# A change to a kernel

A Trainium2 kernel in Tile. Each change is traced through the code before it is run; then its result is given, and at the end why.

## The inputs

From the reference program:

~~~python
kernel_name = 'mk_perceiver_d1_seqx_r2_46bd22'
~~~

The reference program's inputs, by name, type and shape:

~~~text
x: float32 [16, 64, 2048]
ctx_4096: float32 [16, 1601, 2048]
L0_xattn_conv_w: float32 [1, 2, 7]
L0_xattn_bn_gamma: float32 [1]
L0_xattn_bn_beta: float32 [1]
L0_attn_wq: float32 [2048, 2048]
L0_attn_wk: float32 [2048, 512]
L0_attn_wv: float32 [2048, 512]
L0_attn_wo: float32 [2048, 2048]
L0_ffn_gate_w: float32 [8, 2048]
L0_ffn_base_w: float32 [2048, 2048]
L0_ffn_base_b: float32 [2048]
L0_ffn_lora_A: float32 [8, 16, 2048]
L0_ffn_lora_B: float32 [8, 2048, 16]
~~~

## The kernel

This version passes the check below. Lines that stand in the diff are not repeated here, as marked.

~~~python
from contextlib import ExitStack
import numpy as np
import concourse.bass as bass
import concourse.tile as tile
# ... lines 5 to 10 stand in the diff
P = 128
B, S, D = 16, 64, 2048
T = B * S
NC = D // P
# ... lines 15 to 22 stand in the diff
PAD = -3.0e38
C_ID, C_COS, C_SIN, C_MASK, C_SHIFT = 0, 128, 192, 256, 320
N_SHIFT = 390
N_CONST = C_SHIFT + N_SHIFT
def constants():
    c = np.zeros((P, N_CONST), np.float32)
    c[:, C_ID:C_ID + P] = np.eye(P, dtype=np.float32)
    freqs = np.float32(1.0) / np.float32(10000.0) ** (
# ... lines 31 to 44 stand in the diff
    nc = tc.nc
# ... lines 46 to 88 stand in the diff
        nc.scalar.dma_start(out=gsb, in_=gamma.partition_broadcast(P))
        bsb = gp.tile([P, 1], F32, name="bsb")
        nc.scalar.dma_start(out=bsb, in_=beta.partition_broadcast(P))
# ... lines 92 to 98 stand in the diff
                else:
                    nc.vector.scalar_tensor_tensor(
                        band[:, ch, :], shift, w, band[:, ch, :], ALU.mult, ALU.add)
# ... lines 102 to 110 stand in the diff
                    nc.sync.dma_start(out=c[:, :CTX], in_=cT[b, k * P:(k + 1) * P, :])
                    nc.gpsimd.memset(c[:, CTX:], BIG)
                    m8 = tp.tile([P, 4, 8], F32, tag="m8", name=f"m8_{b}_{k}")
                    for r in range(4):
                        nc.vector.max(out=m8[:, r, :], in_=c)
                        nc.vector.match_replace(
                            out=c, in_to_replace=m8[:, r, :], in_values=c, imm_value=GONE)
                    last = tp.tile([P, 72], F32, tag="last", name=f"last_{b}_{k}")
                    nc.scalar.copy(last[:, :S], c[:, :S])
# ... lines 120 to 131 stand in the diff
            v = pooled[:, 1, side, :, :]
            nc.vector.tensor_scalar(v, v, 1.0 / S, S / n, ALU.mult, ALU.mult)
        pz = bank("pz")
        pz4 = pz.rearrange("p (s k b) -> p s k b", s=2, k=NC)
        for ch in range(2):
            nc.tensor.matmul(pz4, band[:, ch, P:2 * P], pooled[:, ch, :, :, :],
                             start=(ch == 0), stop=False)
        for ch in range(2):
            nc.tensor.matmul(pz4[:, :, :NC - 1, :], band[:, ch, :P], pooled[:, ch, :, 1:, :],
# ... lines 141 to 147 stand in the diff
        stat = gp.tile([P, 2, 2], F32, name="stat")
        for what in range(2):
            if what == 0:
                nc.vector.tensor_reduce(part, g2, AX.X, ALU.add)
            else:
                sq = gp.tile([P, 2, NC * B], F32, name="sq")
                for side in range(2):
                    nc.vector.tensor_scalar(
                        g2[:, side, :], g2[:, side, :], stat[:, 0, side:side + 1], None,
                        ALU.subtract)
                nc.vector.tensor_tensor(sq, g2, g2, ALU.mult)
                nc.vector.tensor_reduce(part, sq, AX.X, ALU.add)
            pst = bank(f"pst_{what}")
            nc.tensor.matmul(pst[:, :2], mean_w, part, start=True, stop=True)
            nc.vector.tensor_scalar(stat[:, what, :], pst[:, :2], 1.0 / 16, None, ALU.mult)
        rs = gp.tile([P, 2], F32, name="rs")
        nc.scalar.activation(rs, stat[:, 1, :], AF.Sqrt, bias=eps)
        nc.vector.reciprocal(rs, rs)
        for side in range(2):
            g = g2[:, side, :]
# ... lines 168 to 371 stand in the diff
    import concourse.bacc as bacc
    from concourse.bass_utils import run_bass_kernel_spmd
    a = np.asarray
    ins = {
        "xT": a(x).reshape(T, D).T,
        "cT": a(ctx_4096).transpose(0, 2, 1),
        "cst": constants(),
# ... lines 379 to 388 stand in the diff
        "la": blocks(a(L0_ffn_lora_A).reshape(E * R, D).T)[0],
        "lb": a(L0_ffn_lora_B).transpose(0, 2, 1).reshape(E * R, D),
    }
    nc = bacc.Bacc("TRN2", target_bir_lowering=False, num_devices=1)
    arrays, args = {}, []
    for name, v in ins.items():
        arrays[f"in_{name}_dram"] = v = np.ascontiguousarray(v)
        args.append(nc.dram_tensor(f"in_{name}_dram", v.shape, mybir.dt.from_np(v.dtype),
                                   kind="ExternalInput").ap())
    args.append(nc.dram_tensor("out_0_dram", (D, T), F32, kind="ExternalOutput").ap())
    with tile.TileContext(nc) as tc:
        block_kernel(tc, *args)
    r = run_bass_kernel_spmd(nc, [arrays], core_ids=[0])
    return np.ascontiguousarray(r.results[0]["out_0_dram"].T).reshape(B, S, D)
~~~

## The check

Each version is built for the chip and then run in the instruction-level simulator with its race detector on. The run must end, and the outputs must be finite and agree with the reference within bounds. A version can fail by a data race, a semaphore race, a deadlock, NaN or inf, wrong values, a read of memory that it has not written, or a refusal by the build. The simulator fills memory that was never written with NaN and refuses most reads of bytes that still belong to an earlier tile. Tile gives a tile its slot at its first write; tiles of one tag take their slots in the order in which the code first writes them, while other ready work may be reordered; a deadlock over slots is found when the kernel is built.

## Change 1, to the kernel above

~~~diff
--- before.py
+++ after.py
@@ -5,6 +5,8 @@
 from concourse import mybir
 from concourse._compat import with_exitstack
 F32 = mybir.dt.float32
+F32R = mybir.dt.float32r
+U8 = mybir.dt.uint8
 AF = mybir.ActivationFunctionType
 ALU = mybir.AluOpType
 AX = mybir.AxisListType
@@ -15,8 +17,12 @@
 CTX = 1601
 K_TOP = 38
 HD, NH, NKV = 64, 32, 8
+REPS = NH // NKV
+KP = NKV // 2
 E, R = 8, 16
 HALF = T // 2
+HB = B // 2
+CK = 4
 EPS = 1e-5
 BIG = float(np.finfo(np.float32).max)
 GONE = float(np.finfo(np.float32).min)
@@ -31,14 +37,13 @@
         np.arange(0, HD, 2, dtype=np.float32) / np.float32(HD))
     ang = np.outer(np.arange(S, dtype=np.float32), freqs.astype(np.float32)).astype(np.float32)
     c[:, C_COS:C_COS + S] = np.tile(np.cos(ang).T, (4, 1))
-    c[:, C_SIN:C_SIN + S] = np.tile(np.sin(ang).T, (4, 1))
+    sin = np.sin(ang).T
+    c[:, C_SIN:C_SIN + S] = np.concatenate([-sin, sin, -sin, sin])
     q = np.arange(P)[:, None] % S
     c[:, C_MASK:C_MASK + S] = np.where(np.arange(S)[None, :] > q, np.float32(-1e30), np.float32(0))
     p = np.arange(P)
     c[p, C_SHIFT + p + 131] = 1.0
     return c
-def halves():
-    return [(h, slice(h * HALF, (h + 1) * HALF)) for h in range(2)]
 @with_exitstack
 def block_kernel(ctx: ExitStack, tc: tile.TileContext, xT, cT, cst, cw, gamma, beta,
                  wq, wk, wv, wo, gw, bw, bb, la, lb, outT):
@@ -46,43 +51,31 @@
     PSUM = bass.MemoryType.PSUM
     const = ctx.enter_context(tc.tile_pool(name="const", bufs=1))
     big = ctx.enter_context(tc.tile_pool(name="big", bufs=1))
-    ps = ctx.enter_context(tc.tile_pool(name="ps", bufs=8, space=PSUM))
+    kvp = ctx.enter_context(tc.tile_pool(name="kvp", bufs=1))
+    psj = ctx.enter_context(tc.tile_pool(name="psj", bufs=4, space=PSUM))
+    psa = ctx.enter_context(tc.tile_pool(name="psa", bufs=4, space=PSUM))
     dram = ctx.enter_context(tc.tile_pool(name="dram", bufs=1, space=bass.MemoryType.DRAM))
     def bank(name):
-        return ps.tile([P, 512], F32, tag="ps", name=name)
+        return psa.tile([P, 512], F32, tag="psa", name=name)
+    def jbank(name):
+        return psj.tile([P, 512], F32, tag="psj", name=name)
     mean_w = const.tile([P, P], F32, name="mean_w")
     nc.vector.memset(mean_w, 1.0 / D)
     eps = const.tile([P, 1], F32, name="eps")
     nc.vector.memset(eps, EPS)
-    x1_d = dram.tile([NC, P, T], F32, name="x1_d")
-    def layernorm(pool, dst, src, nm):
-        mean = pool.tile([P, T], F32, tag="ln_mean", name=f"mean_{nm}")
-        rstd = pool.tile([P, T], F32, tag="ln_rstd", name=f"rstd_{nm}")
-        pm = [bank(f"pm_{nm}_{h}") for h, _ in halves()]
-        for k in range(NC):
-            for h, cols in halves():
-                nc.tensor.matmul(pm[h], mean_w, src[:, k, cols], start=(k == 0), stop=(k == NC - 1))
-        for h, cols in halves():
-            nc.scalar.copy(mean[:, cols], pm[h])
-        pv = [bank(f"pv_{nm}_{h}") for h, _ in halves()]
-        for k in range(NC):
-            eng = nc.gpsimd if k % 2 else nc.vector
-            eng.tensor_tensor(dst[:, k, :], src[:, k, :], mean, ALU.subtract)
-            sq = pool.tile([P, T], F32, tag="ln_sq", name=f"sq_{nm}_{k}", bufs=2)
-            nc.scalar.activation(sq, dst[:, k, :], AF.Square)
-            for h, cols in halves():
-                nc.tensor.matmul(pv[h], mean_w, sq[:, cols], start=(k == 0), stop=(k == NC - 1))
-        for h, cols in halves():
-            nc.scalar.activation(rstd[:, cols], pv[h], AF.Sqrt, bias=eps)
-            nc.vector.reciprocal(rstd[:, cols], rstd[:, cols])
-        for k in range(NC):
-            eng = nc.gpsimd if k % 2 else nc.vector
-            eng.tensor_tensor(dst[:, k, :], dst[:, k, :], rstd, ALU.mult)
-    X = big.tile([P, NC, T], F32, tag="A", name="X")
-    F = big.tile([P, NC, T], F32, tag="B", name="F")
+    csb = const.tile([P, C_SHIFT], F32, name="csb")
+    nc.scalar.dma_start(out=csb, in_=cst[:, :C_SHIFT])
+    ident = csb[:, C_ID:C_ID + P]
+    mean0 = const.tile([P, T], F32, name="mean0")
+    std0 = const.tile([P, T], F32, name="std0")
+    rstds = const.tile([P, 2, HALF], F32, name="rstds")
+    gate = const.tile([P, 2, NC, B], F32, name="gate")
+    y_d = [dram.tile([NC, P, HALF], F32, name=f"y_d{h}") for h in range(2)]
+    X = [big.tile([P, NC, HALF], F32, tag=f"half{h}", name=f"X{h}") for h in range(2)]
+    M = kvp.tile([P, 2, NC, HALF], U8, tag="kv", name="M")
     with tc.tile_pool(name="gate", bufs=1) as gp:
-        csb = gp.tile([P, N_CONST], F32, name="csb")
-        nc.scalar.dma_start(out=csb, in_=cst)
+        band_c = gp.tile([P, N_SHIFT], F32, name="band_c")
+        nc.scalar.dma_start(out=band_c, in_=cst[:, C_SHIFT:])
         wsb = gp.tile([P, 14], F32, name="wsb")
         nc.scalar.dma_start(out=wsb, in_=cw.partition_broadcast(P))
         gsb = gp.tile([P, 1], F32, name="gsb")
@@ -92,7 +85,7 @@
         band = gp.tile([P, 2, 3 * P], F32, name="band")
         for ch in range(2):
             for t in range(7):
-                shift = csb[:, C_SHIFT + t:C_SHIFT + t + 3 * P]
+                shift = band_c[:, t:t + 3 * P]
                 w = wsb[:, ch * 7 + t:ch * 7 + t + 1]
                 if t == 0:
                     nc.vector.tensor_scalar(band[:, ch, :], shift, w, None, ALU.mult)
@@ -102,9 +95,30 @@
         pooled = gp.tile([P, 2, 2, NC, B], F32, name="pooled")
         with tc.tile_pool(name="ln1", bufs=1) as lnp, tc.tile_pool(name="top", bufs=2) as tp:
             for k in range(NC):
-                nc.scalar.dma_start(out=X[:, k, :], in_=xT[k * P:(k + 1) * P, :])
-            layernorm(lnp, X, X, "x")
+                for h in range(2):
+                    nc.scalar.dma_start(out=X[h][:, k, :],
+                                        in_=xT[k * P:(k + 1) * P, h * HALF:(h + 1) * HALF])
+            for h in range(2):
+                cols = slice(h * HALF, (h + 1) * HALF)
+                pm = bank(f"pm0_{h}")
+                for k in range(NC):
+                    nc.tensor.matmul(pm, mean_w, X[h][:, k, :], start=(k == 0), stop=(k == NC - 1))
+                nc.scalar.copy(mean0[:, cols], pm)
+                pv = bank(f"pv0_{h}")
+                for k in range(NC):
+                    nc.vector.tensor_tensor(X[h][:, k, :], X[h][:, k, :], mean0[:, cols],
+                                            ALU.subtract)
+                    sq = lnp.tile([P, HALF], F32, tag="sq", name=f"sq0_{h}_{k}", bufs=2)
+                    nc.scalar.activation(sq, X[h][:, k, :], AF.Square)
+                    nc.tensor.matmul(pv, mean_w, sq, start=(k == 0), stop=(k == NC - 1))
+                nc.scalar.activation(std0[:, cols], pv, AF.Sqrt, bias=eps)
+                rstd = lnp.tile([P, HALF], F32, tag="rstd0", name=f"rstd0_{h}")
+                nc.vector.reciprocal(rstd, std0[:, cols])
+                for k in range(NC):
+                    nc.vector.tensor_tensor(X[h][:, k, :], X[h][:, k, :], rstd, ALU.mult)
             for b in range(B):
+                h, b8 = divmod(b, HB)
+                cols = slice(b8 * S, (b8 + 1) * S)
                 sel = tp.tile([P, NC, 72], F32, tag="sel", name=f"sel_{b}")
                 for k in range(NC):
                     c = tp.tile([P, CTX + 2], F32, tag="c", name=f"c_{b}_{k}", bufs=4)
@@ -120,12 +134,14 @@
                     nc.vector.max(out=last[:, S:], in_=c)
                     nc.vector.match_replace(
                         out=sel[:, k, :], in_to_replace=last[:, S:], in_values=last, imm_value=GONE)
-                cols = slice(b * S, (b + 1) * S)
+                Xb = X[h][:, :, cols]
+                nc.vector.tensor_scalar(M[:, h, :, cols], sel[:, :, :S], GONE, None, ALU.is_equal)
+                f = tp.tile([P, NC, S], F32, tag="f", name=f"f_{b}", bufs=1)
                 nc.vector.scalar_tensor_tensor(
-                    F[:, :, cols], sel[:, :, :S], GONE, X[:, :, cols], ALU.is_equal, ALU.mult)
+                    f, sel[:, :, :S], GONE, Xb, ALU.is_equal, ALU.mult)
                 rest = tp.tile([P, NC, S], F32, tag="rest", name=f"rest_{b}", bufs=1)
-                nc.gpsimd.tensor_tensor(rest, X[:, :, cols], F[:, :, cols], ALU.subtract)
-                for side, src in ((0, F[:, :, cols]), (1, rest)):
+                nc.gpsimd.tensor_tensor(rest, Xb, f, ALU.subtract)
+                for side, src in ((0, f), (1, rest)):
                     nc.vector.tensor_reduce(pooled[:, 0, side, :, b], src, AX.X, ALU.max)
                     nc.vector.tensor_reduce(pooled[:, 1, side, :, b], src, AX.X, ALU.add)
         for side, n in ((0, K_TOP), (1, S - K_TOP)):
@@ -141,7 +157,6 @@
                              start=False, stop=False)
             nc.tensor.matmul(pz4[:, :, 1:, :], band[:, ch, 2 * P:], pooled[:, ch, :, :NC - 1, :],
                              start=False, stop=(ch == 1))
-        gate = gp.tile([P, 2, NC, B], F32, name="gate")
         g2 = gate.rearrange("p s k b -> p s (k b)")
         nc.vector.tensor_copy(g2, pz.rearrange("p (s n) -> p s n", s=2))
         part = gp.tile([P, 2], F32, name="part")
@@ -168,204 +183,335 @@
             nc.vector.tensor_scalar(g, g, rs[:, side:side + 1], gsb, ALU.mult, ALU.mult)
             nc.vector.tensor_scalar(g, g, bsb, 0.0, ALU.add, ALU.max)
         nc.scalar.activation(g2, g2, AF.Sigmoid)
-        with tc.tile_pool(name="apply", bufs=2) as ap:
+    nc.vector.tensor_tensor(gate[:, 0], gate[:, 0], gate[:, 1], ALU.subtract)
+    spool = ctx.enter_context(tc.tile_pool(name="spool", bufs=1))
+    wp = ctx.enter_context(tc.tile_pool(name="wp", bufs=3))
+    tp = ctx.enter_context(tc.tile_pool(name="tp", bufs=2))
+    def split(hi, lo, src):
+        nc.scalar.copy(hi, src)
+        nc.vector.tensor_tensor(lo, src, hi.bitcast(F32), ALU.subtract)
+    def weights(src, nm):
+        raw = wp.tile([P, 512], F32, tag="raw", name=f"w_{nm}", bufs=4)
+        nc.sync.dma_start(out=raw, in_=src)
+        hi = wp.tile([P, 512], F32R, tag="hi", name=f"wh_{nm}")
+        lo = wp.tile([P, 512], F32R, tag="lo", name=f"wl_{nm}")
+        split(hi, lo, raw)
+        return hi, lo
+    def product(out, w, x, start, stop):
+        nc.tensor.matmul(out, w[0], x[0], start=start, stop=False)
+        nc.tensor.matmul(out, w[0], x[1], start=False, stop=False)
+        nc.tensor.matmul(out, w[1], x[0], start=False, stop=stop)
+    def operand(h, nm):
+        return tuple(spool.tile([P, NC, HALF], F32R, tag=f"s{i}", name=f"s{i}_{nm}{h}")
+                     for i in range(2))
+    def project(wsrc, xs, nm, last=True):
+        out = jbank(f"pp_{nm}")
+        for c in range(NC // CK):
+            hi, lo = weights(wsrc[:, c * 512:(c + 1) * 512], f"{nm}_{c}")
+            for i in range(CK):
+                k = c * CK + i
+                cols = slice(i * P, (i + 1) * P)
+                product(out, (hi[:, cols], lo[:, cols]), (xs[0][:, k, :], xs[1][:, k, :]),
+                        k == 0, last and k == NC - 1)
+        return out
+    def mixed(h):
+        cols = slice(h * HALF, (h + 1) * HALF)
+        if h == 0:
+            pm, pv = bank(f"pm1_{h}"), bank(f"pv1_{h}")
+        acc = [tp.tile([P, HALF], F32, tag=f"acc{i}", name=f"acc{i}_{h}", bufs=1) for i in range(2)] if h else None
+        for k in range(NC):
+            u = tp.tile([P, HALF], F32, tag="ta", name=f"u_{h}_{k}")
+            for b in range(HB):
+                bc = slice(b * S, (b + 1) * S)
+                g1, g0 = (gate[:, s, k, h * HB + b:h * HB + b + 1] for s in range(2))
+                if b < 4:
+                    nc.scalar.activation(u[:, bc], M[:, h, k, bc], AF.Identity, bias=g0, scale=g1)
+                else:
+                    nc.vector.tensor_scalar(u[:, bc], M[:, h, k, bc], g1, g0, ALU.mult, ALU.add)
+            nc.vector.tensor_tensor(u, u, std0[:, cols], ALU.add)
+            x = X[h][:, k, :]
+            nc.vector.tensor_tensor(x, x, u, ALU.mult)
+            sq = tp.tile([P, HALF], F32, tag="tb", name=f"sq1_{h}_{k}")
+            nc.scalar.activation(sq, x, AF.Square)
+            if h == 0:
+                nc.tensor.matmul(pm, mean_w, x, start=(k == 0), stop=(k == NC - 1))
+                nc.tensor.matmul(pv, mean_w, sq, start=(k == 0), stop=(k == NC - 1))
+            elif k == 0:
+                nc.gpsimd.tensor_copy(acc[0], x)
+                nc.gpsimd.tensor_copy(acc[1], sq)
+            else:
+                nc.gpsimd.tensor_tensor(acc[0], acc[0], x, ALU.add)
+                nc.vector.tensor_tensor(acc[1], acc[1], sq, ALU.add)
+        return (pm, pv) if h == 0 else acc
+    def moments(h, sums):
+        cols = slice(h * HALF, (h + 1) * HALF)
+        if h:
+            pm, pv = bank(f"pm1_{h}"), bank(f"pv1_{h}")
+            nc.tensor.matmul(pm, mean_w, sums[0], start=True, stop=True)
+            nc.tensor.matmul(pv, mean_w, sums[1], start=True, stop=True)
+        else:
+            pm, pv = sums
+        mean, rstd = std0[:, cols], rstds[:, h, :]
+        nc.scalar.copy(mean, pm)
+        t = tp.tile([P, HALF], F32, tag="ta", name=f"m2_{h}")
+        nc.vector.tensor_tensor(t, mean, mean, ALU.mult)
+        nc.vector.tensor_tensor(t, pv, t, ALU.subtract)
+        nc.scalar.activation(t, t, AF.Sqrt, bias=eps)
+        nc.vector.reciprocal(rstd, t)
+        nc.vector.tensor_tensor(mean0[:, cols], mean0[:, cols], mean, ALU.add)
+    def normed(h):
+        for k in range(NC):
+            x = X[h][:, k, :]
+            nc.vector.tensor_tensor(x, x, std0[:, h * HALF:(h + 1) * HALF], ALU.subtract)
+            nc.scalar.dma_start(out=y_d[h][k], in_=x)
+            nc.vector.tensor_tensor(x, x, rstds[:, h, :], ALU.mult)
+    def split_half(src, xs):
+        for k in range(NC):
+            split(xs[0][:, k, :], xs[1][:, k, :], src[:, k, :])
+    def split_heads(Q, xs):
+        for k in range(NC):
+            src = grouped(Q)[:, k // REPS, k % REPS // 2, :, k % 2, :]
+            split(*(v[:, k, :].rearrange("p (b s) -> p b s", s=S) for v in xs), src)
+    cosb, sinb = (csb[:, c:c + S].unsqueeze(1).to_broadcast([P, HB, S]) for c in (C_COS, C_SIN))
+    maskb = csb[:, C_MASK:C_MASK + S].unsqueeze(1).to_broadcast([P, HB, S])
+    def rotated(dst, p, nm):
+        sw = tp.tile([P, HALF], F32, tag="ta", name=f"sw_{nm}")
+        for i in range(4):
+            j = i ^ 1
+            nc.scalar.copy(sw[32 * i:32 * i + 32, :], p[32 * j:32 * j + 32, :])
+        t = tp.tile([P, HALF], F32, tag="tb", name=f"t_{nm}")
+        t, p, sw = (v.rearrange("p (b s) -> p b s", s=S) for v in (t, p, sw))
+        nc.vector.tensor_tensor(t, p, cosb, ALU.mult)
+        nc.gpsimd.tensor_tensor(sw, sw, sinb, ALU.mult)
+        nc.vector.tensor_tensor(dst, t, sw, ALU.add)
+    def keys_values(h, xs, both):
+        KV = kvp.tile([P, 2, 4, HALF], F32, tag="kv", name=f"KV{h}")
+        V, KT = KV[:, 0], KV[:, 1]
+        steps = [(0, 1)] if both else [(0,), (1,)]
+        for step in steps:
+            pk = [jbank(f"pk{h}_{m}") for m in range(4)] if 1 in step else None
+            pv = [(bank if both else jbank)(f"pv{h}_{m}") for m in range(4)] if 0 in step else None
             for k in range(NC):
-                xl = ap.tile([P, T], F32, tag="xl", name=f"xl_{k}", bufs=3)
-                nc.sync.dma_start(out=xl, in_=xT[k * P:(k + 1) * P, :])
-                rest = ap.tile([P, B, S], F32, tag="rest", name=f"rest2_{k}")
-                t = ap.tile([P, B, S], F32, tag="t", name=f"t_{k}")
-                x3 = X[:, k, :].rearrange("p (b c) -> p b c", b=B)
-                f3 = F[:, k, :].rearrange("p (b c) -> p b c", b=B)
-                ga = [gate[:, s, k, :].unsqueeze(2).to_broadcast([P, B, S]) for s in range(2)]
-                nc.gpsimd.tensor_tensor(rest, x3, f3, ALU.subtract)
-                nc.vector.tensor_tensor(t, f3, ga[0], ALU.mult)
-                nc.gpsimd.tensor_tensor(rest, rest, ga[1], ALU.mult)
-                nc.vector.tensor_tensor(t, t, rest, ALU.add)
-                nc.vector.tensor_tensor(x3, t, xl.rearrange("p (b c) -> p b c", b=B), ALU.add)
-                nc.sync.dma_start(out=x1_d[k], in_=X[:, k, :])
-    with tc.tile_pool(name="ln2", bufs=1) as lnp:
-        layernorm(lnp, X, X, "x1")
-    csb = const.tile([P, C_SHIFT], F32, name="csb2")
-    nc.scalar.dma_start(out=csb, in_=cst[:, :C_SHIFT])
-    ident = csb[:, C_ID:C_ID + P]
-    wp = ctx.enter_context(tc.tile_pool(name="wp", bufs=3))
-    def weights(src, nm):
-        w = wp.tile([P, NC, P], F32, tag="w", name=f"w_{nm}")
-        nc.sync.dma_start(out=w, in_=src.rearrange("p (k c) -> p k c", k=NC))
-        return w
-    def project(w, src, nm):
-        out = [bank(f"pp_{nm}_{h}") for h, _ in halves()]
-        for k in range(NC):
-            for h, cols in halves():
-                nc.tensor.matmul(out[h], w[:, k, :], src[:, k, cols],
-                                 start=(k == 0), stop=(k == NC - 1))
-        return out
-    with tc.tile_pool(name="kv", bufs=1) as kvp:
-        V = kvp.tile([P, T // P, NKV * HD], F32, name="V")
-        KT = kvp.tile([P, 4, T], F32, name="KT")
-        QT = big.tile([P, NC * T], F32, tag="B", name="QT")
-        Q7 = QT.rearrange("p (g z y b r s) -> p g z y b r s", g=2, z=2, y=2, b=B, r=2)
-        with tc.tile_pool(name="rope", bufs=2) as rp:
+                x = xs[0][:, k, :], xs[1][:, k, :]
+                first, last = k == 0, k == NC - 1
+                if pk:
+                    w = weights(wk[k], f"k{h}_{k}")
+                    for m in range(4):
+                        cols = slice(m * P, (m + 1) * P)
+                        product(pk[m], [v[:, cols] for v in w], x, first, last)
+                if pv:
+                    w = weights(wv[k], f"v{h}_{k}")
+                    for m in range(4):
+                        cols = slice(m * P, (m + 1) * P)
+                        product(pv[m], [v[:, cols] for v in x], w, first, last)
             for m in range(4):
-                w = weights(wv[m], f"v{m}")
-                for t4 in range(2):
-                    pvv = bank(f"pvv_{m}_{t4}").rearrange("p (t c) -> p t c", t=4)
-                    for t in range(4):
-                        tt = t4 * 4 + t
-                        for k in range(NC):
-                            nc.tensor.matmul(pvv[:, t, :], X[:, k, tt * P:(tt + 1) * P], w[:, k, :],
-                                             start=(k == 0), stop=(k == NC - 1))
-                    nc.scalar.copy(V[:, t4 * 4:t4 * 4 + 4, m * P:(m + 1) * P], pvv)
-            cos, sin = (csb[:, c:c + S].unsqueeze(1).to_broadcast([P, B // 2, S])
-                        for c in (C_COS, C_SIN))
-            def rotated(dst, i, wsrc, nm):
-                w = [weights(wsrc[i + z], f"{nm}{i + z}") for z in range(2)]
-                pr, pi = (project(w[z], X, f"{nm}{i + z}") for z in range(2))
-                for h, cols in halves():
-                    re, im = (v[h].rearrange("p (b s) -> p b s", s=S) for v in (pr, pi))
-                    for z, (a, b, op) in enumerate(((cos, sin, ALU.subtract), (sin, cos, ALU.add))):
-                        ta = rp.tile([P, B // 2, S], F32, tag="ta", name=f"ta_{nm}_{i}_{h}_{z}")
-                        tb = rp.tile([P, B // 2, S], F32, tag="tb", name=f"tb_{nm}_{i}_{h}_{z}")
-                        nc.vector.tensor_tensor(ta, re, a, ALU.mult)
-                        nc.vector.tensor_tensor(tb, im, b, ALU.mult)
-                        nc.gpsimd.tensor_tensor(
-                            dst[z][:, h * (B // 2):(h + 1) * (B // 2), :], ta, tb, op)
-            for i in range(0, 4, 2):
-                rotated([KT[:, i + z, :].rearrange("p (b s) -> p b s", s=S) for z in range(2)],
-                        i, wk, "k")
-            for i in range(0, NC, 2):
-                g, r = divmod(i // 2, 4)
-                rotated([Q7[:, g, z, r // 2, :, r % 2, :] for z in range(2)], i, wq, "q")
-        O = big.tile([P, NC, T], F32, tag="A", name="O")
-        O6 = O.rearrange("p t (h b e s) -> p t h b e s", h=2, e=2, s=S)
-        mask = csb[:, C_MASK:C_MASK + S].unsqueeze(1).to_broadcast([P, B // 2, S])
-        with tc.tile_pool(name="att", bufs=2) as at:
-            for h in range(2):
-                for kv in range(NKV):
-                    g, j = divmod(kv, 4)
-                    rows = slice(32 * j, 32 * j + 32)
-                    for r2 in range(2):
-                        nm = f"{h}_{kv}_{r2}"
-                        psc = bank(f"psc_{nm}").rearrange("p (b s) -> p b s", s=S)
-                        for i in range(B // 2):
-                            b = h * (B // 2) + i
-                            tok = slice(b * S, (b + 1) * S)
-                            for z in range(2):
-                                nc.tensor.matmul(
-                                    psc[:, i, :], Q7[rows, g, z, r2, b].rearrange("p r s -> p (r s)"),
-                                    KT[rows, 2 * g + z, tok], start=(z == 0), stop=(z == 1))
-                        sc = at.tile([P, B // 2, S], F32, tag="sc", name=f"sc_{nm}")
-                        nc.vector.tensor_tensor(sc, psc, mask, ALU.add)
-                        mx = at.tile([P, B // 2], F32, tag="mx", name=f"mx_{nm}")
-                        nc.vector.tensor_reduce(mx, sc, AX.X, ALU.max)
-                        nc.gpsimd.tensor_tensor(
-                            sc, sc, mx.unsqueeze(2).to_broadcast([P, B // 2, S]), ALU.subtract)
-                        nc.scalar.activation(sc, sc, AF.Exp, scale=1.0 / 8)
-                        sm = at.tile([P, B // 2], F32, tag="sm", name=f"sm_{nm}")
-                        nc.vector.tensor_reduce(sm, sc, AX.X, ALU.add)
-                        nc.vector.reciprocal(sm, sm)
-                        nc.gpsimd.tensor_tensor(
-                            sc, sc, sm.unsqueeze(2).to_broadcast([P, B // 2, S]), ALU.mult)
-                        ppt = bank(f"ppt_{nm}").rearrange("p (b n) -> p b n", n=P)
-                        for i in range(4):
-                            nc.tensor.transpose(
-                                ppt[:, i, :], sc[:, 2 * i:2 * i + 2, :].rearrange("p b s -> p (b s)"),
-                                ident)
-                        pt = at.tile([P, 4, P], F32, tag="pt", name=f"pt_{nm}")
-                        nc.scalar.copy(pt, ppt)
-                        for e in range(2):
-                            er = slice(64 * e, 64 * e + 64)
-                            po = bank(f"po_{nm}_{e}")[:, :4 * S].rearrange("p (b s) -> p b s", s=S)
-                            for i in range(4):
-                                for q in range(2):
-                                    nc.tensor.matmul(
-                                        po[64 * q:64 * q + 64, i, :],
-                                        V[er, h * 4 + i, kv * HD:(kv + 1) * HD],
-                                        pt[er, i, q * S:(q + 1) * S], start=True, stop=True)
-                            dst = O6[:, 2 * kv + r2, h, :, e, :]
-                            if e:
-                                nc.scalar.copy(dst, po)
-                            else:
-                                nc.vector.tensor_copy(dst, po)
-    X2 = big.tile([P, NC, T], F32, tag="B", name="X2")
-    with tc.tile_pool(name="oproj", bufs=3) as op:
-        for m in range(NC):
-            w = weights(wo[m], f"o{m}")
-            xl = op.tile([P, T], F32, tag="xl", name=f"x1l_{m}")
-            nc.scalar.dma_start(out=xl, in_=x1_d[m])
-            acc = project(w, O, f"o{m}")
-            for h, cols in halves():
-                nc.vector.tensor_tensor(X2[:, m, cols], acc[h], xl[:, cols], ALU.add)
-    XN = big.tile([P, NC, T], F32, tag="A", name="XN")
-    with tc.tile_pool(name="ln3", bufs=1) as lnp:
-        layernorm(lnp, XN, X2, "x2")
-    with tc.tile_pool(name="ffn", bufs=1) as fp:
-        LB = fp.tile([P, D], F32, name="LB")
-        nc.scalar.dma_start(out=LB, in_=lb)
-        GW = fp.tile([P, NC, E], F32, name="GW")
-        nc.scalar.dma_start(out=GW, in_=gw.rearrange("p (k e) -> p k e", k=NC))
-        BB = fp.tile([P, NC], F32, name="BB")
-        nc.scalar.dma_start(out=BB, in_=bb)
-        NT = T // P
-        pg = bank("pg")[:, :NT * E].rearrange("p (t e) -> p t e", e=E)
+                if pk:
+                    rotated(KT[:, m, :].rearrange("p (b s) -> p b s", s=S), pk[m], f"k{h}_{m}")
+                if pv:
+                    nc.scalar.copy(V[:, m, :], pv[m])
+        return V, KT
+    def grouped(Q):
+        return Q.rearrange("p k t -> p (k t)").rearrange(
+            "p (k y b r s) -> p k y b r s", k=KP, y=2, b=HB, r=2)
+    def queries(h, xs, kp, Q):
+        for r in range(REPS):
+            p = project(wq[kp * REPS + r], xs, f"q{h}_{kp}_{r}")
+            rotated(grouped(Q)[:, kp, r // 2, :, r % 2, :], p, f"q{h}_{kp}_{r}")
+    def attention(h, kp, Q, V, KT):
+        pt = tp.tile([P, 2, 4, 2, P], F32, tag="pt", name=f"pt{h}_{kp}", bufs=1)
+        for e in range(2):
+            er = slice(64 * e, 64 * e + 64)
+            for y in range(2):
+                nm = f"{h}_{kp}_{e}_{y}"
+                psc = bank(f"psc_{nm}").rearrange("p (b s) -> p b s", s=S)
+                for b in range(HB):
+                    tok = slice(b * S, (b + 1) * S)
+                    nc.tensor.matmul(
+                        psc[:, b, :], grouped(Q)[er, kp, y, b].rearrange("p r s -> p (r s)"),
+                        KT[er, kp, tok], start=True, stop=True)
+                sc = tp.tile([P, HB, S], F32, tag="sc", name=f"sc_{nm}")
+                nc.vector.tensor_tensor(sc, psc, maskb, ALU.add)
+                mx = tp.tile([P, HB], F32, tag="mx", name=f"mx_{nm}")
+                nc.vector.tensor_reduce(mx, sc, AX.X, ALU.max)
+                nc.vector.tensor_tensor(
+                    sc, sc, mx.unsqueeze(2).to_broadcast([P, HB, S]), ALU.subtract)
+                nc.scalar.activation(sc, sc, AF.Exp, scale=1.0 / 8)
+                sm = tp.tile([P, HB], F32, tag="sm", name=f"sm_{nm}")
+                nc.vector.tensor_reduce(sm, sc, AX.X, ALU.add)
+                nc.vector.reciprocal(sm, sm)
+                nc.gpsimd.tensor_tensor(
+                    sc, sc, sm.unsqueeze(2).to_broadcast([P, HB, S]), ALU.mult)
+                ppt = bank(f"ppt_{nm}").rearrange("p (b n) -> p b n", n=P)
+                for i in range(4):
+                    nc.tensor.transpose(
+                        ppt[:, i, :], sc[:, 2 * i:2 * i + 2, :].rearrange("p b s -> p (b s)"),
+                        ident)
+                nc.scalar.copy(pt[:, e, :, y, :], ppt)
+        for i in range(4):
+            po = bank(f"po{h}_{kp}_{i}").rearrange("p (b n) -> p b n", b=2)
+            for e in range(2):
+                for b2 in range(2):
+                    br = slice(64 * b2, 64 * b2 + 64)
+                    kv = 2 * kp + e
+                    nc.tensor.matmul(po[64 * e:64 * e + 64, b2, :],
+                                     V[br, i, kv * HD:(kv + 1) * HD], pt[br, e, i, :, :],
+                                     start=True, stop=True)
+            for y in range(2):
+                dst = grouped(Q)[:, kp, y, 2 * i:2 * i + 2]
+                nc.scalar.copy(dst.rearrange("p b r s -> p b (r s)"), po[:, :, y * P:(y + 1) * P])
+    def oproj(h, xs, m, X2):
+        yl = tp.tile([P, HALF], F32, tag="ta", name=f"yl{h}_{m}")
+        nc.scalar.dma_start(out=yl, in_=y_d[h][m])
+        p = project(wo[m], xs, f"o{h}_{m}")
+        nc.vector.tensor_tensor(X2[:, m, :], p, yl, ALU.add)
+    def norm3(h, X2):
+        cols = slice(h * HALF, (h + 1) * HALF)
+        mean, rstd = std0[:, cols], rstds[:, h, :]
+        acc = tp.tile([P, HALF], F32, tag="acc0", name=f"acc3_{h}", bufs=1)
+        for k in range(NC):
+            if k == 0:
+                nc.vector.tensor_copy(acc, X2[:, k, :])
+            else:
+                nc.vector.tensor_tensor(acc, acc, X2[:, k, :], ALU.add)
+        pm = bank(f"pm3_{h}")
+        nc.tensor.matmul(pm, mean_w, acc, start=True, stop=True)
+        nc.scalar.copy(mean, pm)
+        nc.vector.tensor_tensor(mean0[:, cols], mean0[:, cols], mean, ALU.add)
+        acc = tp.tile([P, HALF], F32, tag="acc1", name=f"acc4_{h}", bufs=1)
+        for k in range(NC):
+            x = X2[:, k, :]
+            nc.vector.tensor_tensor(x, x, mean, ALU.subtract)
+            if k == 0:
+                nc.scalar.activation(acc, x, AF.Square)
+            else:
+                sq = tp.tile([P, HALF], F32, tag="tb", name=f"sq3_{h}_{k}")
+                nc.scalar.activation(sq, x, AF.Square)
+                nc.vector.tensor_tensor(acc, acc, sq, ALU.add)
+        pv = bank(f"pv3_{h}")
+        nc.tensor.matmul(pv, mean_w, acc, start=True, stop=True)
+        nc.scalar.activation(rstd, pv, AF.Sqrt, bias=eps)
+        nc.vector.reciprocal(rstd, rstd)
+    def split3(h, X2, xs):
+        for k in range(NC):
+            t = tp.tile([P, HALF], F32, tag="tb", name=f"xn_{h}_{k}")
+            nc.vector.tensor_tensor(t, X2[:, k, :], rstds[:, h, :], ALU.mult)
+            split(xs[0][:, k, :], xs[1][:, k, :], t)
+    BB = const.tile([P, NC], F32, name="BB")
+    nc.scalar.dma_start(out=BB, in_=bb)
+    GW = [const.tile([P, NC * E], F32 if i == 2 else F32R, name=f"GW{i}") for i in range(3)]
+    nc.scalar.dma_start(out=GW[2], in_=gw)
+    split(GW[0], GW[1], GW[2])
+    def experts(h, xs):
+        NT = HALF // P
+        pg = bank(f"pg{h}")
+        for k in range(NC):
+            cols = slice(k * E, (k + 1) * E)
+            product(pg[:E, :], [g[:, cols] for g in GW[:2]], (xs[0][:, k, :], xs[1][:, k, :]),
+                    k == 0, k == NC - 1)
+        lgT = tp.tile([P, HALF], F32, tag="ta", name=f"lgT{h}")
+        nc.scalar.copy(lgT[:E, :], pg[:E, :])
+        pgt = bank(f"pgt{h}")[:, :NT * E].rearrange("p (t e) -> p t e", e=E)
         for t in range(NT):
-            for k in range(NC):
-                nc.tensor.matmul(pg[:, t, :], XN[:, k, t * P:(t + 1) * P], GW[:, k, :],
-                                 start=(k == 0), stop=(k == NC - 1))
-        lg = fp.tile([P, NT, E + 6], F32, name="lg")
+            nc.tensor.transpose(pgt[:, t, :], lgT[:E, t * P:(t + 1) * P], ident[:E, :E])
+        lg = tp.tile([P, NT, E + 6], F32, name=f"lg{h}", tag="lg", bufs=1)
         nc.vector.memset(lg[:, :, E:], PAD)
-        nc.vector.tensor_copy(lg[:, :, :E], pg)
-        m8 = fp.tile([P, NT, 8], F32, name="m8g")
-        two = fp.tile([P, NT, 8], F32, name="two")
+        nc.vector.tensor_copy(lg[:, :, :E], pgt)
+        m8 = tp.tile([P, NT, 8], F32, name=f"m8g{h}", tag="m8g", bufs=1)
+        two = tp.tile([P, NT, 8], F32, name=f"two{h}", tag="two", bufs=1)
         nc.vector.memset(two[:, :, 2:], PAD)
-        sel = fp.tile([P, NT, E + 6], F32, name="selg")
+        sel = tp.tile([P, NT, E + 6], F32, name=f"selg{h}", tag="selg", bufs=1)
         for t in range(NT):
             nc.vector.max(out=m8[:, t, :], in_=lg[:, t, :E])
         nc.vector.tensor_copy(two[:, :, :2], m8[:, :, :2])
         for t in range(NT):
             nc.vector.match_replace(out=sel[:, t, :], in_to_replace=two[:, t, :],
                                     in_values=lg[:, t, :], imm_value=GONE)
-        ex = fp.tile([P, NT, E], F32, name="ex")
+        ex = tp.tile([P, NT, E], F32, name=f"ex{h}", tag="ex", bufs=1)
         nc.vector.tensor_tensor(ex, lg[:, :, :E], m8[:, :, :1].to_broadcast([P, NT, E]),
                                 ALU.subtract)
         nc.scalar.activation(ex, ex, AF.Exp)
         nc.vector.scalar_tensor_tensor(ex, sel[:, :, :E], GONE, ex, ALU.is_equal, ALU.mult)
-        den = fp.tile([P, NT], F32, name="den")
+        den = tp.tile([P, NT], F32, name=f"den{h}", tag="den", bufs=1)
         nc.vector.tensor_reduce(den, ex, AX.X, ALU.add)
         nc.vector.reciprocal(den, den)
         nc.vector.tensor_tensor(ex, ex, den.unsqueeze(2).to_broadcast([P, NT, E]), ALU.mult)
-        wx = fp.tile([P, NT, E, R], F32, name="wx")
+        wx = tp.tile([P, NT, E, R], F32, name=f"wx{h}", tag="ta")
         for t in range(NT):
             nc.vector.tensor_scalar(wx[:, t], ex[:, t].unsqueeze(2).to_broadcast([P, E, R]),
                                     2.0, None, ALU.mult)
-        low = fp.tile([P, T], F32, name="low")
-        pl = project(weights(la, "la"), XN, "la")
-        for h, cols in halves():
-            pw = bank(f"pw_{h}")
-            for i in range(4):
-                nc.tensor.transpose(pw[:, i * P:(i + 1) * P],
-                                    wx[:, h * 4 + i].rearrange("p e r -> p (e r)"), ident)
-            nc.scalar.copy(low[:, cols], pw)
-            nc.vector.tensor_tensor(low[:, cols], low[:, cols], pl[h], ALU.mult)
+        pw = bank(f"pw{h}")
+        for t in range(NT):
+            nc.tensor.transpose(pw[:, t * P:(t + 1) * P],
+                                wx[:, t].rearrange("p e r -> p (e r)"), ident)
+        low = tp.tile([P, HALF], F32, tag="tb", name=f"low{h}")
+        nc.scalar.copy(low, pw)
+        pl = project(la, xs, f"la{h}")
+        nc.vector.tensor_tensor(low, low, pl, ALU.mult)
+        both = tp.tile([P, 2, HALF], F32R, tag="pt", name=f"parts{h}", bufs=1)
+        parts = both[:, 0, :], both[:, 1, :]
+        split(*parts, low)
+        return parts
+    def ffn(h, xs, X2, low):
+        cols = slice(h * HALF, (h + 1) * HALF)
         for m in range(NC):
-            w = weights(bw[m], f"b{m}")
-            acc = [bank(f"pb_{m}_{h}") for h, _ in halves()]
-            for k in range(NC + 1):
-                lhsT = w[:, k, :] if k < NC else LB[:, m * P:(m + 1) * P]
-                for h, cols in halves():
-                    nc.tensor.matmul(acc[h], lhsT, XN[:, k, cols] if k < NC else low[:, cols],
-                                     start=(k == 0), stop=(k == NC))
-            res = fp.tile([P, T], F32, tag="res", name=f"res_{m}", bufs=3)
-            for h, cols in halves():
-                nc.vector.scalar_tensor_tensor(
-                    res[:, cols], acc[h], BB[:, m:m + 1], X2[:, m, cols], ALU.add, ALU.add)
-            nc.scalar.dma_start(out=outT[m * P:(m + 1) * P, :], in_=res)
+            if m % 4 == 0:
+                w = weights(lb[:, m * P:(m + 4) * P], f"lb{h}_{m}")
+            p = project(bw[m], xs, f"b{h}_{m}", last=False)
+            lc = slice(m % 4 * P, (m % 4 + 1) * P)
+            product(p, [v[:, lc] for v in w], low, False, True)
+            res = tp.tile([P, HALF], F32, tag="ta", name=f"res_{h}_{m}")
+            nc.vector.scalar_tensor_tensor(
+                res, p, BB[:, m:m + 1], X2[:, m, :], ALU.add, ALU.add)
+            nc.vector.tensor_tensor(res, res, mean0[:, cols], ALU.add)
+            nc.scalar.dma_start(out=outT[m * P:(m + 1) * P, cols], in_=res)
+    def new_half(h, nm):
+        return big.tile([P, NC, HALF], F32, tag=f"half{h}", name=f"{nm}{h}")
+    moments(0, mixed(0))
+    normed(0)
+    xs = operand(0, "x")
+    split_half(X[0], xs)
+    sums = mixed(1)
+    V, KT = keys_values(0, xs, True)
+    moments(1, sums)
+    normed(1)
+    Q0 = new_half(0, "Q")
+    for kp in range(KP):
+        queries(0, xs, kp, Q0)
+        attention(0, kp, Q0, V, KT)
+    xs = operand(1, "x")
+    split_half(X[1], xs)
+    Q1 = new_half(1, "Q")
+    for kp in range(KP):
+        queries(1, xs, kp, Q1)
+    V, KT = keys_values(1, xs, False)
+    xs = operand(0, "o")
+    split_heads(Q0, xs)
+    X2 = [new_half(0, "X2_"), None]
+    for m in range(NC):
+        oproj(0, xs, m, X2[0])
+        if m % 4 == 3:
+            attention(1, m // 4, Q1, V, KT)
+    norm3(0, X2[0])
+    xs = operand(1, "o")
+    split_heads(Q1, xs)
+    X2[1] = new_half(1, "X2_")
+    for m in range(NC):
+        oproj(1, xs, m, X2[1])
+    xs = operand(0, "f")
+    split3(0, X2[0], xs)
+    low = experts(0, xs)
+    norm3(1, X2[1])
+    ffn(0, xs, X2[0], low)
+    xs = operand(1, "f")
+    split3(1, X2[1], xs)
+    low = experts(1, xs)
+    ffn(1, xs, X2[1], low)
 def blocks(w):
     k, m = w.shape
     return w.reshape(k // P, P, m // P, P).transpose(2, 1, 0, 3).reshape(m // P, P, k)
-def rotary_blocks(w, reps):
-    v = w.reshape(NC, P, 2, 4, reps, HD // 2, 2).transpose(2, 4, 6, 1, 0, 3, 5)
-    return v.reshape(4 * reps, P, D)
+def rotary(w, reps):
+    v = w.reshape(D, KP, 2, reps, HD // 2, 2)
+    return v.transpose(0, 1, 3, 2, 5, 4).reshape(D, NKV * reps * HD)
 def kernel(x, ctx_4096, L0_xattn_conv_w, L0_xattn_bn_gamma, L0_xattn_bn_beta, L0_attn_wq,
            L0_attn_wk, L0_attn_wv, L0_attn_wo, L0_ffn_gate_w, L0_ffn_base_w, L0_ffn_base_b,
            L0_ffn_lora_A, L0_ffn_lora_B):
@@ -379,10 +525,11 @@
         "cw": a(L0_xattn_conv_w).reshape(1, 14),
         "gamma": a(L0_xattn_bn_gamma).reshape(1, 1),
         "beta": a(L0_xattn_bn_beta).reshape(1, 1),
-        "wq": rotary_blocks(a(L0_attn_wq), NH // NKV),
-        "wk": rotary_blocks(a(L0_attn_wk), 1),
-        "wv": blocks(a(L0_attn_wv)),
-        "wo": blocks(a(L0_attn_wo)),
+        "wq": blocks(rotary(a(L0_attn_wq), REPS)),
+        "wk": rotary(a(L0_attn_wk), 1).reshape(NC, P, NKV * HD),
+        "wv": a(L0_attn_wv).reshape(NC, P, NKV * HD),
+        "wo": blocks(a(L0_attn_wo).reshape(KP, 2, REPS, HD, D).transpose(0, 2, 1, 3, 4)
+                     .reshape(D, D)),
         "gw": a(L0_ffn_gate_w).reshape(E, NC, P).transpose(2, 1, 0).reshape(P, NC * E),
         "bw": blocks(a(L0_ffn_base_w).T),
         "bb": a(L0_ffn_base_b).reshape(NC, P).T,
~~~

### Trace

1. Hunks in diff order.
 - Constants F32R, U8, REPS=4, KP=4, HB=8, CK=4. The sine table gains signs per 32-row block.
 - Pools: `ps` (8 banks) becomes `psj` 4 + `psa` 4. `kvp`, per-half `X`, u8 mask `M`, `mean0`, `std0`, `rstds`, `gate` and `y_d` are new.
 - Gate phase: `band_c`, a layernorm per half, and mask `M` plus a temporary `f` in place of `F`.
 - Main phase: `spool`, `wp`, `tp`, split float32r products, `mixed`, `moments`, `rotated`, `keys_values`, `attention`, `norm3`, `experts`, `ffn`.
 - Host: weight layouts for q, k, v, o.

2. SBUF space, main phase, bytes per partition.
 - const: 512+32+1280+4096+4096+4096+2048+64+1536 = 17760.
 - big: 2×32768 = 65536. kvp: 16384. spool: 65536.
 - wp: 4×2048+3×2048+3×2048 = 20480.
 - tp: ta 4096, tb 4096, acc 4096, pt 8192, sc 4096, mx and sm 128, lg 224, m8g 128, two 128, selg 224, ex 128, den 32 = 25568.
 - The total is 211264, against about 208 KiB. It fits by about 1,500 bytes. PSUM holds 4+4 = 8 banks.

3. Mixing algebra. X holds (x−mean)/std. The wanted value is LN·(std + g1 + M(g0−g1)) + mean0. `gate[:, 0]` becomes the difference and is used as scale, and `gate[:, 1]` is the bias. `std0` is added before the product. `mean0` is constant per token, so the second norm may drop it, and `mean0 += mean` restores it in `ffn`. `y_d` stores the centred value, `norm3` adds its own mean, and `ffn` adds `mean0`. The values close.

4. Does M die before KV0 takes the one `kv` slot? `mixed(1)` is traced before `keys_values(0, ...)` and is M's last reader. Its sums for h=1 sit in `acc0`/`acc1`, not PSUM, so the four `pv` banks of `psa` are free. KV1 comes after all four `attention(0, ...)` calls. No cycle.

5. The tags `s0`/`s1` hold x0, x1, o0, o1, f0, f1. Each is first written after the previous one's readers in code: x1 after `queries(0)`, o0 after `keys_values(1)`, o1 after `oproj(0, 15)` and `attention(1, 3)`, f1 after `ffn(0)`. `half0` goes X0, Q0, X2_0; `half1` goes X1, Q1, X2_1. These close.

6. Could `lb` weights deadlock? `w` from `m % 4 == 0` lives through 16 later `hi` tiles with 3 slots. Slots come from a free pool, so one stays held and the other two circulate. `parts` in `pt` is replaced only after `ffn(0)`. Closed.

7. Rotation. Columns are ordered kp, rep, e, z, i, so partition = 64e+32z+i. `j = i ^ 1` swaps z; the signs −sin, +sin give re·cos−im·sin and im·cos+re·sin. The copies use 32-row starts. `t` takes one PSUM input and `cosb` from SBUF; GpSimd sees only SBUF. All bytes of `sw` are written by four copies. Correct.

8. Scores. Q rows `er` (64) with `KT[er, kp, tok]` write `psc[:, b, :]`, 8×64 = 512 columns. One `psc` tile sees only one `e`, hence one row tile (0 or 64). The next `e` has another PSUM tile. Two live tiles never share a bank, and a reused slot waits for the evacuation. Closed.

9. Output product. `po` is one bank, viewed as [128, 2, 256]. Trips for i=0:
 - e=0, b2=0: V rows 0-63, output partitions 0-63, columns 0-255.
 - e=0, b2=1: V rows 64-127, output partitions 0-63, columns 256-511.
 - e=1, b2=0: rows 0-63, partitions 64-127, columns 0-255.
 - e=1, b2=1: rows 64-127, partitions 64-127, columns 256-511.
 
 The row tile follows from where `V[br, i, ...]` and `pt[br, e, i, :, :]` start: 0 for b2=0 and 64 for b2=1. The first two matmuls therefore come from different row tiles and write one bank in quadrants 0 and 1. The removed code had `po = bank(f"po_{nm}_{e}")` with `er` fixed, so each bank saw one row tile.

10. Is there anything that orders them? The Trainium skill's page "PSUM — Partial Sum Buffer" says that different row tiles may not access the same bank at the same time, that software must synchronize them, and that two such writes of one tiling mode into one bank × quadrant raise a collision. Disjoint columns do not help. The page "TensorE: Matmul & The Clock Gate" says matmuls on different row groups run concurrently, starting about 4 ns apart; completion in program order is not separation in time. Tile gives two TensorE instructions queue order only. Between b2=0 and b2=1 the code has no other-engine instruction and no wait. The conflict stays open for kp=0, i=0, and it repeats for every i, kp and both halves.

11. Do values survive otherwise? `pt[:, e, :, y, :]` holds keys (b2, s) on partitions and queries (r s) on columns. V batch 2i+b2 sits at rows 64·b2. The output lands at partition 64e+d, and `wo` is ordered kp, rep, e, d to match `split_heads`. O overwrites Q block kp only after its scores are read. The moving operand is [64, 2, 128] against an output of [64, 256]; the element counts agree at 256, while whether the builder wants equal ranks is not shown.

12. Float32r operands. Both parts of each product are written as F32R, by a ScalarE copy and a VectorE subtract, before any matmul reads them. `start` is set only on the first of the three products and `stop` only on the last; with `last=False` the `lb` product closes the group. `GW` is loaded and then split. Only one accumulating group is open per bank. Closed.

13. Experts. `lgT[:E, :]` is written before the transpose with `ident[:E, :E]`. `lg`, `two` and `sel` are fully written before being read. `wx` at 2048 bytes fits `ta`. Closed.

14. Weighing. Space, slots, layouts and arithmetic close. One fault stands: `po` receives writes from row tiles 0 and 64 in the same bank and quadrants with nothing between them, first at half 0, kp 0, i 0. It does not depend on a rare schedule, because the two matmuls are neighbours in the code. The forecast is a PSUM bank conflict. The remaining doubt is whether the check's detector models concurrency of row tiles; if it does not, the version should pass.

Verdict before the run: it fails with a data race (chance of passing: 40 in 100).

### Result

The version failed with a data race.

~~~text
PsumBankConflict: PSUM bank conflict (core 0): PE WRITE(po0_0_0_6352) and the earlier PE WRITE(po0_0_0_6352) both use PSUM bank 6, partitions 0-31, and nothing orders them: the earlier instruction is PE instruction #827 and engine PE is only synchronized with PE instructions through #810. PSUM collision: two Tensor Engine matmuls from different row tiles (stationary operands at SBUF partitions 0 and 64, tiling mode 64x64) write the same PSUM bank quadrant (partitions 0-63 and 0-63) without ordering. The PE array runs different row tiles of one tiling mode concurrently; on trn2 this is NRT error 1004 (PSUM_COLLISION) at 4 or more fp32 columns per matmul and silently wrong sums at 1-2 columns.
Prior Instruction I-6353 :  PE Matmult out=[dt.float32@po0_0_0_6352_set:[[512, 64], [1, 256]]] in=[dt.float32@pt0_0_6251_set:[[2048, 64], [1, 256]], dt.float32@KV0_5238_set:[[4096, 64], [1, 64]]] start_tensor_calc=True stop_tensor_calc=True tile_size=(64, 64) tile_position=(0, 0) 
Current Instruction I-6354 :  PE Matmult out=[dt.float32@po0_0_0_6352_set+256:[[512, 64], [1, 256]]] in=[dt.float32@pt0_0_6251_set+131072:[[2048, 64], [1, 256]], dt.float32@KV0_5238_set+262144:[[4096, 64], [1, 64]]] start_tensor_calc=True stop_tensor_calc=True tile_size=(64, 64) tile_position=(64, 0) 
~~~

## Trying a fix

Steps 9 and 10 found it: I-6353 at tile_position (0, 0) and I-6354 at (64, 0) are `b2` 0 and 1 of `po0_0_0`, both in bank 6, partitions 0-63, unordered. Each `b2` needs its own PSUM tile; `e` changes only the column tile.

~~~diff
--- before.py
+++ after.py
@@ -349,15 +349,15 @@
                 nc.scalar.copy(pt[:, e, :, y, :], ppt)
         for i in range(4):
-            po = bank(f"po{h}_{kp}_{i}").rearrange("p (b n) -> p b n", b=2)
-            for e in range(2):
-                for b2 in range(2):
-                    br = slice(64 * b2, 64 * b2 + 64)
+            for b2 in range(2):
+                po = bank(f"po{h}_{kp}_{i}_{b2}")
+                br = slice(64 * b2, 64 * b2 + 64)
+                for e in range(2):
                     kv = 2 * kp + e
-                    nc.tensor.matmul(po[64 * e:64 * e + 64, b2, :],
+                    nc.tensor.matmul(po[64 * e:64 * e + 64, :2 * P],
                                      V[br, i, kv * HD:(kv + 1) * HD], pt[br, e, i, :, :],
                                      start=True, stop=True)
-            for y in range(2):
-                dst = grouped(Q)[:, kp, y, 2 * i:2 * i + 2]
-                nc.scalar.copy(dst.rearrange("p b r s -> p b (r s)"), po[:, :, y * P:(y + 1) * P])
+                for y in range(2):
+                    dst = grouped(Q)[:, kp, y, 2 * i + b2]
+                    nc.scalar.copy(dst.rearrange("p r s -> p (r s)"), po[:, y * P:(y + 1) * P])
     def oproj(h, xs, m, X2):
         yl = tp.tile([P, HALF], F32, tag="ta", name=f"yl{h}_{m}")
~~~

Every `po` tile now receives one row tile, and its two matmuls write separate partition halves. Live tiles hold separate banks, and a reused slot waits for the ScalarE copies. Eight short-lived `po` tiles per call replace four within the same four `psa` slots, so SBUF and PSUM totals stand. The `psc` tiles already see one row tile each. What remains is a fault later in the run, such as wrong values, that the conflict hid. Chance of passing: 87 in 100.

The patched version passed the check.

The pass confirms the cause: the conflict is gone and no second fault was behind it; the patched version was not run on a chip. The patch cures the fault by placement, adding no wait, and both halves run the patched lines. It gives up the bank shared by `b2` 0 and 1: a call takes eight `po` tiles instead of four, and sixteen evacuation copies, each half as wide, instead of eight.

## Why change 1 failed

The rule that decides is on the Trainium skill's page "PSUM — Partial Sum Buffer": TensorE writes from different row tiles of one tiling mode into one bank quadrant need an order that software supplies. Before the change, `po = bank(f"po_{nm}_{e}")` gave each `er` its own bank, so each bank saw one row tile. A chip would be harmed too (not run): page and message give error 1004 at 4 or more fp32 columns, and each matmul here writes 256.

The trace in hindsight. The forecast was right, though it still left 40 in 100 for a pass. Steps 9 and 10 decided it. Step 1 is false where it says "`gate` and `y_d` are new" in a list that also holds `kvp`: `gate` was already a tile of `gp` and only moved to `const`, and a pool bound to the variable `kvp`, with the name "kv", stood in the removed code. The byte total 211264 recounts correctly. The result settles the doubt of step 14, whether the detector models row tiles, and the rank question of step 11: the build accepted the [64, 2, 128] moving operand, printed as 256 contiguous elements. The pass of the patched version bears out the steps that held the slots, layouts and arithmetic to close.

To carry over. When a change packs several matmuls into one PSUM bank, list the start partition of the stationary operand for each; if two row tiles of one tiling mode reach the same bank quadrant with no wait or explicit drain between them, disjoint columns and queue order do not make it safe.
